# A change to a kernel

A Trainium2 kernel in raw Bass. Each change is traced through the code before it is run; then its result is given, and at the end why.

## The inputs

From the reference program:

~~~python
kernel_name = 'mk_metaformer_d2_conv_nchw512_r4_ae82f1'
~~~

The reference program's inputs, by name, type and shape:

~~~text
x: float32 [8, 128, 24, 24]
L0_conv_wdw: float32 [4, 32, 1, 3, 3]
L0_conv_bdw: float32 [4, 32]
L0_conv_gdw: float32 [4, 32]
L0_conv_bedw: float32 [4, 32]
L0_conv_mdw: float32 [4, 32]
L0_conv_vdw: float32 [4, 32]
L0_conv_ws: float32 [4, 4, 1, 1]
L0_conv_bs: float32 [4]
L0_conv_gs: float32 [4]
L0_conv_bes: float32 [4]
L0_conv_ms: float32 [4]
L0_conv_vs: float32 [4]
L0_conv_wo: float32 [128, 128, 1, 1]
L0_conv_bo: float32 [128]
L0_conv_go: float32 [128]
L0_conv_beo: float32 [128]
L0_conv_mo: float32 [128]
L0_conv_vo: float32 [128]
L0_ffn_gate_w: float32 [128, 8]
L0_ffn_gate_b: float32 [8]
L0_ffn_w1: float32 [8, 128, 512]
L0_ffn_b1: float32 [8, 512]
L0_ffn_w2: float32 [8, 512, 128]
L0_ffn_b2: float32 [8, 128]
L1_conv_conv_w: float32 [128, 8, 3, 3]
L1_conv_bn1_gamma: float32 [128]
L1_conv_bn1_beta: float32 [128]
L1_conv_bn2_gamma: float32 [128]
L1_conv_bn2_beta: float32 [128]
L1_conv_prelu_a: float32 [128]
L1_ffn_gate_w: float32 [128, 8]
L1_ffn_gate_b: float32 [8]
L1_ffn_w1: float32 [8, 128, 512]
L1_ffn_b1: float32 [8, 512]
L1_ffn_w2: float32 [8, 512, 128]
L1_ffn_b2: float32 [8, 128]
~~~

## The kernel

This version passes the check below. Parts that the changes do not touch are left out, as marked.

~~~python
from contextlib import ExitStack
import concourse.bass as bass
from concourse import mybir
F32 = mybir.dt.float32
F16 = mybir.dt.float16
BF16 = mybir.dt.bfloat16
I32 = mybir.dt.int32
ALU = mybir.AluOpType
ACT = mybir.ActivationFunctionType
AX = mybir.AxisListType
P = 128
B, C, H, W = 8, 128, 24, 24
HW = H * W
T = B * HW
NT = T // P
E, F, TOPK = 8, 512, 2
FC = F // P
CQ = C // 4
RATES = (1, 6, 12, 18)
CONV_GROUPS = 16
GI = C // CONV_GROUPS
CH = HW // 2
NCH = T // CH
RH = H // 2
HALF = B // 4
NBATCH = 4
TB = NT // NBATCH
GT = 3
NGRP = NT // GT
GPB = TB // GT
CPB = NCH // NBATCH
SUB = 2
SR = SUB * P
REGION = T + SR
ROW = C + 2
RING = 4
UNROLL = 2 * RING
SLOTS = T * TOPK // SR + E - 1
XS, WS_, HS = 64.0, 64.0, 16.0
LN_EPS_T, LN_EPS_C, BN_EPS = 1e-5, 1e-6, 1e-5
HP, WP = H + 2, W + 2
def metaformer_kernel(nc, t, out):
    x_cm = t["x"].rearrange("b c h w -> c b (h w)")
    x_ic = t["x"].rearrange("(h b) (g c) y x -> h g b c (y x)", b=4, c=CQ)
    out_cm = out.rearrange("b c h w -> c b (h w)")
    with ExitStack() as ctx:
        def sb(name, shape, dt):
            return ctx.enter_context(nc.sbuf_tensor(name, shape, dt))
        def sem(name):
            return ctx.enter_context(nc.semaphore(name))
        ctx.enter_context(nc.allow_non_contiguous_dma(reason="small parameter tables"))
        routed = [nc.dram_tensor(f"routed{l}", (E * REGION + SR, ROW), F32).ap() for l in range(2)]
        expert_out = [nc.dram_tensor(f"expert_out{l}", (TOPK * T, C), F32).ap() for l in range(2)]
        slab_a = sb("slab_a", [P, T], F32)
        slab_t = sb("slab_t", [P, T], F32)
        slab_b = sb("slab_b", [P, T], F32)
        slab_c = sb("slab_c", [P, T], F32)
        slab_d = sb("slab_d", [P, T], F32)
        rows = sb("rows", [P, 2 * TOPK * TB * ROW], F32)
        rows_v = rows[:].rearrange("p (n k t w) -> p n k t w", n=2, k=TOPK, w=ROW)
        w1hi = [sb(f"w1hi{l}", [P, E * F], F16) for l in range(2)]
        w1lo = [sb(f"w1lo{l}", [P, E * F], F16) for l in range(2)]
        w2hi = [sb(f"w2hi{l}", [P, E * F], F16) for l in range(2)]
        w2lo = [sb(f"w2lo{l}", [P, E * F], F16) for l in range(2)]
        b1_cols = sb("b1_cols", [P, 2 * E * FC], F32)
        b2_all = sb("b2_all", [P, 2 * E * C], F32)
        ring_yb = sb("ring_yb", [P, 2, SUB, C], F32)
        tok = slab_t[:].rearrange("p (t c) -> p t c", c=C)
        tok_b = slab_b[:].rearrange("p (t c) -> p t c", c=C)
        tok_c = slab_c[:].rearrange("p (t c) -> p t c", c=C)
        xic = slab_b[:].rearrange("p (g h n) -> p g h n", g=4, h=HALF)
        yic = slab_c[:].rearrange("p (g h n) -> p g h n", g=4, h=HALF)
        sq = slab_d[:, T // 2:T].rearrange("p (g n) -> p g n", g=4)
        ycm = slab_d[:].rearrange("p (b n) -> p b n", b=B)
        std = slab_t[:, T - 2 * HW:T].rearrange("p (q n) -> p q n", n=CH)
        sign_words = B * HP * WP // 2
        signs = slab_d[:, 0:sign_words].bitcast(BF16).rearrange("p (b y x) -> p b y x", b=B, y=HP)
        diag = [w[:, E * F - 9 * P * 2:E * F].bitcast(F32).rearrange("p (t m) -> p t m", m=P)
                for w in (w2lo[1], w1lo[1])]
        b1_rows = w1lo[1][0:2 * E * FC, 1280:1280 + 2 * P].bitcast(F32)
        zrelu = w2hi[1][:, 0:4 * CH].bitcast(F32).rearrange("p (s n) -> p s n", n=CH)
        orelu = [w[:, 4 * CH:4 * CH + 2 * CPB * CH].bitcast(F32) for w in (w2hi[1], w2lo[0])]
        wo_raw = w1hi[1][:, 0:2 * P].bitcast(F32)
        convw = w1hi[1][:, 2 * P:2 * P + 2 * GI * 9].bitcast(F32).rearrange("p (i t) -> p i t", t=9)
        convw_sign = w1hi[1][:, 1024:1024 + GI * 9].bitcast(BF16)
        convw_full = w1hi[1][:, 2048:2048 + 9 * P].bitcast(BF16).rearrange("p (t m) -> p t m", m=P)
        par_rows = w1lo[1][0:40, 0:2 * P].bitcast(F32)
        convw_abs = w1lo[1][:, 512:512 + 2 * GI * 9].bitcast(F32)
        group_mask = w1lo[1][:, 1024:1024 + P].bitcast(BF16)
        ring_rows = slab_c[:, 0:RING * SUB * ROW].rearrange("p (s j w) -> p s j w", j=SUB, w=ROW)
        ring_y = slab_c[:, 2048:2048 + RING * SUB * C].rearrange("p (s j c) -> p s j c", j=SUB, c=C)
        ring_xt = slab_c[:, 3200:3200 + 2 * SR].bitcast(F16).rearrange("p (s k m) -> p s k m", k=2, m=SR)
        ring_h = slab_b[:, 0:2 * FC * SR].rearrange("p (s n) -> p s n", n=FC * SR)
        ring_hhi = slab_b[:, 2048:2048 + FC * SR].bitcast(F16).rearrange("p (s n) -> p s n", n=FC * SR)
        ring_hlo = slab_b[:, 3072:3072 + FC * SR].bitcast(F16).rearrange("p (s n) -> p s n", n=FC * SR)
        ident = sb("ident", [P, P], F32)
        ident16 = sb("ident16", [P, P], F16)
        identb = sb("identb", [P, P], BF16)
        earlier = sb("earlier", [P, P], BF16)
        onesb = sb("onesb", [P, P], BF16)
        onesf = sb("onesf", [1, E], F32)
        block_mean = sb("block_mean", [P, P], F32)
        all_mean = sb("all_mean", [P, P], F32)
        mix = sb("mix", [P, P], F32)
        wo_t = sb("wo_t", [P, P], F32)
        convw_t = sb("convw_t", [P, 9, P], BF16)
        out_row = sb("out_row", [P, TOPK, NT], I32)
        rev = sb("rev", [P, E], F32)
        tile_no = sb("tile_no", [1, SLOTS], F32)
        fill = sb("fill", [P, SUB, ROW], F32)
        ring_meta = sb("ring_meta", [P, RING, SUB, 2], F32)
        ring_b1 = sb("ring_b1", [P, RING, FC], F32)
        par = sb("par", [P, 40], F32)
        wdw = sb("wdw", [P, 4, 9], F32)
        ws_b = sb("ws_b", [P, 4], F32)
        fold = sb("fold", [P, 16], F32)
        gate_w = [sb(f"gate_w{l}", [P, E], F32) for l in range(2)]
        gate_b = [sb(f"gate_b{l}", [P, E], F32) for l in range(2)]
        sums = sb("sums", [P, NT, 6], F32)
        mv = sb("mv", [P, NT, 2], F32)
        rstd = sb("rstd", [P, 2, TB], F32)
        rstdx = sb("rstdx", [P, 2, TB], F32)
        shift = sb("shift", [P, 2, TB], F32)
        prob = sb("prob", [P, TB, E], F32)
        tmp = sb("tmp", [P, TB, E], F32)
        best = sb("best", [P, TOPK, TB, E], F32)
        top = sb("top", [P, TOPK, TB], F32)
        red = sb("red", [P, TB], F32)
        chosen = sb("chosen", [P, TB + 1, E], BF16)
        pos = sb("pos", [P, TB + 1, E], F32)
        carry = sb("carry", [P, E], F32)
        slot_f = sb("slot_f", [P, TOPK, TB], F32)
        slot_ix = sb("slot_ix", [P, 2, TOPK, TB], I32)
        fill_ix = sb("fill_ix", [1, E], I32)
        small = sb("small", [P, 16], F32)
        small_i = sb("small_i", [1, E], I32)
        tab_expert = sb("tab_expert", [1, SLOTS + UNROLL + 1], I32)
        tab_row = sb("tab_row", [1, SLOTS + UNROLL + 1], I32)
        bn_sums = sb("bn_sums", [P, NCH, 6], F32)
        bn1 = sb("bn1", [P, 4], F32)
        bn2 = sb("bn2", [P, 8], F32)
        banks = [ctx.enter_context(nc.psum_tensor(f"bank{i}", [P, 512], F32)) for i in range(8)]
# ... lines 143 to 181 left out
        rows_ready = [sem(f"rows_ready{l}") for l in range(2)]
        scattered = [[sem(f"scattered{l}_{n}") for n in range(2)] for l in range(2)]
        fill_ready = [sem(f"fill_ready{l}") for l in range(2)]
        filled = [sem(f"filled{l}") for l in range(2)]
        table_ready = [sem(f"table_ready{l}") for l in range(2)]
        ld_ring = [sem(f"ld_ring{s}") for s in range(RING)]
        xt_ready = [sem(f"xt_ready{l}") for l in range(2)]
        meta_copied = [sem(f"meta_copied{l}") for l in range(2)]
# ... lines 190 to 197 left out
        y_copied = [sem(f"y_copied{l}") for l in range(2)]
        y_stored = [sem(f"y_stored{s}") for s in range(RING)]
        ld_last = [sem(f"ld_last{u}") for u in range(GPB)]
        ld_y = [[sem(f"ld_y{k}_{n}") for n in range(NBATCH)] for k in range(TOPK)]
        sum_ready = [sem(f"sum_ready{l}") for l in range(2)]
        var1 = sem("var1"); scale1 = sem("scale1"); std1 = sem("std1"); xn1_ready = sem("xn1_ready")
# ... lines 204 to 210 left out
        ENG = mybir.EngineType
        N_TAIL = (SLOTS - 1) // UNROLL * UNROLL
        REST = SLOTS - N_TAIL
        def table_values(engine, table, base, n, most):
            _, values = nc.values_load_multi_w_load_instructions(
                table[0:1, bass.ds(base, n)], engines=[engine], min_val=0, max_val=most,
                skip_runtime_bounds_check_because="the table's entries are clamped to this range")
            return values
        def slot_tiles(s):
            return len(range(s, SLOTS, RING))
        def ring_round(l, base, k):
            return base * (16 // RING) + 16 * (k // RING + l * slot_tiles(k % RING) + 1)
        def stored_round(l, base, k):
            return base * (16 * SUB // RING) + 16 * SUB * (k // RING + l * slot_tiles(k % RING) + 1)
        N_CONSTS = 18
        N_BRANCH, N_PAR = 5 + 5, 5 + 5
        N_SETUP = 1 + 2 + 9
        N_PE = (1, 2)
        BN_ORDER = ((0, 1, 2, 3), (0, 2, 3, 1))
        def normed(h, g):
            before = h * (4 + N_PE[0])
            return before + sum(2 if m < N_PE[h] else 1 for m in BN_ORDER[h][:BN_ORDER[h].index(g) + 1])
        def scatter_goal(n):
            return 16 * TOPK * TB * (n // 2 + 1)
        block = ctx.enter_context(nc.Block())
        @block.sync
        def _(sp):
# ... lines 238 to 258 left out
            def shuffle(h):
                for g in BN_ORDER[h]:
                    sp.wait_ge(bn_ready, normed(h, g))
                    for b in range(4):
                        sp.dma_start(ycm[CQ * g:CQ * g + CQ, 4 * h + b, :],
                                     yic[CQ * b:CQ * b + CQ, g, h, :]).then_inc(ld_ycm[4 * h + b], 16)
            def load_w1(l, slab):
                sp.dma_start(slab[:, 0:E * F].rearrange("p (e f) -> p e f", e=E),
                             t[f"L{l}_ffn_w1"].rearrange("e d f -> d e f")).then_inc(ld_w[l][0], 16)
            def load_w2(l, slab):
                sp.dma_start(slab[:, 0:E * F].rearrange("p (e c d) -> p e c d", e=E, c=FC),
                             t[f"L{l}_ffn_w2"].rearrange("e (c p) d -> p e c d", p=P)).then_inc(ld_w[l][1], 16)
            def load_weights():
                sp.wait_ge(taps_ready, 8 - sum(N_PE))
                sp.wait_ge(dw_ready, 2 * sum(N_PE))
                load_w1(0, slab_b)
                for b in range(B):
                    sp.wait_ge(ld_ycm[b], 64)
                load_w2(0, slab_c)
                sp.wait_ge(z_ready, NCH)
                load_w1(1, slab_d)
            def fill_padding(l):
                sp.wait_ge(fill_ready[l], 1)
                _, ends = nc.values_load_multi_w_load_instructions(
                    fill_ix[0:1, :], engines=[ENG.SP], min_val=0, max_val=E * REGION - SR,
                    skip_runtime_bounds_check_because="a region's rows end at least a slot tile before it does")
                sp.dma_start(routed[l][E * REGION:E * REGION + SR, :].rearrange("(j p) w -> p j w", p=P),
                             fill[:]).then_inc(filled[l], 16)
                for e in range(E):
                    sp.dma_start(routed[l][bass.ds(ends[e], SR), :].rearrange("(j p) w -> p j w", p=P), fill[:])\
                      .then_inc(filled[l], 16)
            def expert_loads(l):
                sp.wait_ge(table_ready[l], 2)
                for n in range(2):
                    sp.wait_ge(scattered[l][n], scatter_goal(NBATCH - 2 + n))
                sp.wait_ge(filled[l], 16 * (E + 1))
                sp.wait_ge(lo_ready[0], 2)
                def step(base, k, row, first):
                    if not first:
                        sp.wait_ge(meta_copied[l], base + (k - RING + 1))
                    sp.dma_start(ring_rows[:, k % RING],
                                 routed[l][bass.ds(row, SR), :].rearrange("(j p) w -> p j w", p=P))\
                      .then_inc(ld_ring[k % RING], 16)
                first_rows = table_values(ENG.SP, tab_row, 0, UNROLL, E * REGION)
                for k in range(UNROLL):
                    step(0, k, first_rows[k], k < RING)
                with sp.Fori(UNROLL, N_TAIL, UNROLL) as i0:
                    row = table_values(ENG.SP, tab_row, i0, UNROLL, E * REGION)
                    for k in range(UNROLL):
                        step(i0, k, row[k], False)
                row = table_values(ENG.SP, tab_row, N_TAIL, REST, E * REGION)
                for k in range(REST):
                    step(N_TAIL, k, row[k], False)
            def load_outputs(l):
                for s in range(RING):
                    sp.wait_ge(y_stored[s], 16 * SUB * (l + 1) * slot_tiles(s))
                pieces = [(k, n) for n in range(NBATCH) for k in range(TOPK)]
                for k, n in pieces if l == 0 else sorted(pieces)[:-1]:
                    src = expert_out[l][k * T + n * TB * P:k * T + (n + 1) * TB * P, :]
                    sp.dma_start((tok_b, tok_c)[k][:, n * TB:(n + 1) * TB, :],
                                 src.rearrange("(t p) c -> p t c", p=P)).then_inc(ld_y[k][n], 16)
                if l == 1:
                    for m in range(GPB):
                        u = NGRP - GPB + m
                        src = expert_out[1][T + u * GT * P:T + (u + 1) * GT * P, :]
                        sp.dma_start(tok_c[:, u * GT:(u + 1) * GT, :],
                                     src.rearrange("(t p) c -> p t c", p=P)).then_inc(ld_last[m], 16)
# ... lines 326 to 335 left out
            expert_loads(1)
            load_outputs(1)
            for b, images in ((0, 2), (2, 2), (4, 2), (6, 1), (7, 1)):
                sp.wait_ge(out_ready, -(-(b + images) * HW // (GT * P)))
                sp.dma_start(out_cm[:, b:b + images, :],
                             slab_a[:, b * HW:(b + images) * HW].rearrange("p (b n) -> p b n", b=images))\
                  .then_inc(stored, 16)
            sp.wait_ge(stored, 16 * 5)
        @block.gpsimd
        def _(pool):
            count = [0]
            def const(ins):
                ins.then_inc(consts, 1)
                count[0] += 1
            pool.memset(block_mean[:], 0.0).then_inc(mean_blocks, 1)
            for b in range(4):
                pool.wait_ge(mean_blocks, 1 + b)
                pool.memset(block_mean[CQ * b:CQ * b + CQ, CQ * b:CQ * b + CQ], 1.0 / C).then_inc(mean_blocks, 1)
            pool.wait_ge(mean_blocks, 5)
            for m in (ident, ident16, identb):
                const(pool.memset(m[:], 0.0))
            const(pool.memset(earlier[:], 1.0))
            pool.wait_ge(consts, 4)
            for m in (ident, ident16, identb):
                const(pool.affine_select(out=m[:], in_=m[:], compare_op=ALU.not_equal, fill=1.0, base=0,
                                         pattern=[[-1, P]], channel_multiplier=1))
            const(pool.affine_select(out=earlier[:], in_=earlier[:], compare_op=ALU.is_gt, fill=0.0, base=0,
                                     pattern=[[1, P]], channel_multiplier=-1))
            const(pool.memset(onesb[:], 1.0))
            const(pool.memset(all_mean[:], 1.0 / C))
            const(pool.memset(onesf[:], 1.0))
            const(pool.memset(chosen[:], 0.0))
            for k in range(TOPK):
                const(pool.iota(out_row[:, k, :], pattern=[[P, NT]], base=k * T, channel_multiplier=1))
            const(pool.iota(rev[:], pattern=[[-1, E]], base=E, channel_multiplier=0,
                            allow_small_or_imprecise_dtypes=True))
            const(pool.iota(tile_no[:], pattern=[[1, SLOTS]], base=0, channel_multiplier=0,
                            allow_small_or_imprecise_dtypes=True))
            const(pool.memset(fill[:, :, 0:C + 1], 0.0))
            const(pool.iota(fill[:, :, C + 1].bitcast(I32), pattern=[[P, SUB]], base=TOPK * T, channel_multiplier=1))
            assert count[0] == N_CONSTS
            for i, name in enumerate(("bdw", "gdw", "bedw", "mdw", "vdw")):
                pool.dma_start(par_rows[4 * i:4 * i + 4, :].rearrange("r (b c) -> r b c", b=4),
                             t["L0_conv_" + name].unsqueeze(1).to_broadcast([4, 4, CQ])).then_inc(ld_branch, 16)
            for i, name in enumerate(("bs", "gs", "bes", "ms", "vs")):
                pool.dma_start(par_rows[20 + i:21 + i, :].rearrange("r (c o) -> r c o", o=4),
                             t["L0_conv_" + name].rearrange("(a b o) -> a b o", a=1, b=1)
                             .to_broadcast([1, CQ, 4])).then_inc(ld_branch, 16)
            for l in range(2):
                pool.dma_start(b1_rows[l * E * FC:(l + 1) * E * FC, :],
                             t[f"L{l}_ffn_b1"].rearrange("e (c p) -> (e c) p", p=P)).then_inc(ld_b1, 16)
            for g in range(4):
                pool.dma_start(ws_b[CQ * g:CQ * g + CQ, :],
                             t["L0_conv_ws"][:, g:g + 1, 0, 0].rearrange("o g -> g o").to_broadcast([CQ, 4]))\
                  .then_inc(ld_ws, 16)
            pool.wait_ge(consts, N_CONSTS)
            gm = group_mask.rearrange("p (g i) -> p g i", i=GI)
            pool.affine_select(out=gm, in_=onesb[:].rearrange("p (g i) -> p g i", i=GI), compare_op=ALU.is_ge,
                               fill=0.0, base=0, pattern=[[-GI, CONV_GROUPS], [0, GI]],
                               channel_multiplier=1).then_inc(mask_ready, 1)
            pool.wait_ge(mask_ready, 1)
            pool.affine_select(out=gm, in_=gm, compare_op=ALU.is_ge, fill=0.0, base=GI - 1,
                               pattern=[[GI, CONV_GROUPS], [0, GI]], channel_multiplier=-1).then_inc(mask_ready, 1)
            def scatter_rows(l):
                for n in range(NBATCH):
                    pool.wait_ge(rows_ready[l], n + 1)
                    for j in range(TB):
                        for k in range(TOPK):
                            pool.indirect_dma_start(
                                routed[l], bass.IndirectOffsetOnAxis(ap=slot_ix[:, n % 2, k, j:j + 1], axis=0),
                                rows_v[:, n % 2, k, j, :], None, bounds_check=E * REGION - 1,
                                oob_is_err=False).then_inc(scattered[l][n % 2], 16)
            def scatter_outputs(l):
                def step(i, s, bound):
                    pool.wait_ge(y_copied[l], i + 1)
                    pool.sem_inc(scatter_turn, 1)
                    for j in range(SUB):
                        pool.indirect_dma_start(
                            expert_out[l],
                            bass.IndirectOffsetOnAxis(ap=ring_meta[:, s, j, 1:2].bitcast(I32), axis=0),
                            ring_y[:, s, j, :], None, bounds_check=bound,
                            oob_is_err=False).then_inc(y_stored[s], 16)
                with pool.register(f"last_row{l}") as last_row:
                    pool.reg_mov(last_row, TOPK * T - 1)
                    bound = pool.snap(last_row)
                    with pool.Fori(0, N_TAIL, UNROLL) as i0:
                        for k in range(UNROLL):
                            step(i0 + k, k % RING, bound)
                    for k in range(REST):
                        step(N_TAIL + k, k, bound)
            scatter_rows(0)
            scatter_outputs(0)
            pool.memset(slab_d[:, 0:sign_words], 0.0).then_inc(signs_zero, 1)
            scatter_rows(1)
            scatter_outputs(1)
        @block.scalar
        def _(sc):
            for b in range(4):
                sc.dma_start(wdw[CQ * b:CQ * b + CQ, :, :],
                             t["L0_conv_wdw"].rearrange("g c a y x -> c g (a y x)")).then_inc(ld_wdw, 16)
            def prepare_0():
                sc.wait_ge(setup_var, 1)
                nc.scalar.activation(fold[:, 8:15], fold[:, 0:7], ACT.Sqrt).then_inc(setup_sqrt, 1)
                sc.wait_ge(prep_t, 2)
                nc.scalar.activation(wo_t[:], banks[5][:, 0:P], ACT.Copy).then_inc(setup_act, 1)
                sc.wait_ge(ld_conv, 16)
                nc.scalar.activation(convw_sign.rearrange("p (i t) -> p i t", t=9), convw, ACT.Sign)\
                  .then_inc(setup_act, 1)
            def prepare_1():
                for k in range(3):
                    sc.wait_ge(convw_tp, k + 1)
                    nc.scalar.activation(convw_t[:, 3 * k:3 * k + 3, :],
                                         banks[4 + k][:].bitcast(BF16)[:, 0:3 * P].rearrange("p (t m) -> p t m", m=P),
                                         ACT.Copy).then_inc(setup_act, 1)
            def norm_half(h):
                for q in (2 * h, 2 * h + 1):
                    c0 = (q % 2) * CH
                    sc.wait_ge(centred, q + 1)
                    nc.scalar.activation(sq[:, :, c0:c0 + CH], xic[:, :, h, c0:c0 + CH], ACT.Square)\
                      .then_inc(sq_ready, 1)
            def norm_half_end(h):
                for q in (2 * h, 2 * h + 1):
                    sc.wait_ge(vare_ready, q + 1)
                    nc.scalar.activation(std[:, q, :], std[:, q, :], ACT.Sqrt).then_inc(std_ready, 1)
            def bn(h, g):
                if h == 0:
                    sc.wait_ge(par_ready, 1)
                if g < N_PE[h]:
                    for r in range(2):
                        sc.wait_ge(dw_ready, 2 * N_PE[0] * h + 2 * g + r + 1)
                        nc.scalar.activation(yic[:, g, h, r * CH:r * CH + CH], bank_dw[r][:, 0:CH], ACT.Relu,
                                             bias=par[:, 8 + g:9 + g], scale=par[:, 4 + g:5 + g]).then_inc(bn_ready, 1)
                else:
                    sc.wait_ge(taps_ready, (4 - N_PE[0]) * h + g - N_PE[h] + 1)
                    nc.scalar.activation(yic[:, g, h, :], yic[:, g, h, :], ACT.Relu,
                                         bias=par[:, 8 + g:9 + g], scale=par[:, 4 + g:5 + g]).then_inc(bn_ready, 1)
            def mix_batch(n):
                def z(j):
                    sc.wait_ge(z_ready, j + 1)
                    if j >= 2:
                        sc.wait_ge(o_ready, j - 1)
                    nc.scalar.activation(zrelu[:, j % 2, :], bank_z[j % 2][:, 0:CH], ACT.Relu,
                                         bias=par[:, 22:23], scale=par[:, 21:22]).then_inc(zr_ready, 1)
                def o(j):
                    sc.wait_ge(o_ready, j + 1)
                    at = slice((j % CPB) * CH, (j % CPB + 1) * CH)
                    nc.scalar.activation(orelu[n % 2][:, at], bank_o[j % 2][:, 0:CH], ACT.Relu,
                                         bias=par[:, 27:28], scale=par[:, 26:27]).then_inc(or_ready, 1)
                z(CPB * n)
                if n >= 2:
                    sc.wait_ge(stream[0], n - 1)
                for j in range(CPB * n, CPB * n + CPB):
                    if j + 1 < CPB * n + CPB:
                        z(j + 1)
                    o(j)
            def copy_tokens(l, n):
                for u in range(GPB * n, GPB * n + GPB):
                    sc.wait_ge(tp_ready[l], u + 1)
                    nc.scalar.activation(slab_t[:, u * GT * P:(u + 1) * GT * P], bank_tp[u % 2][:, 0:GT * P],
                                         ACT.Copy).then_inc(tok_ready[l], 1)
            def route_batch(l, n):
# ... lines 497 to 501 left out
                nc.scalar.activation(prob[:], prob[:], ACT.Exp).then_inc(lg_exp[l], 1)
                r = rows_v[:, n % 2]
                if n >= 2:
                    sc.wait_ge(scattered[l][n % 2], scatter_goal(n - 2))
                sc.wait_ge(tok_scale[l], n + 1)
                for j in range(TB):
# ... lines 508 to 513 left out
            def weights_high(l, k):
                src, dst = (((slab_b, w1hi[0]), (slab_c, w2hi[0])), ((slab_d, w1hi[1]), (slab_b, w2hi[1])))[l][k]
                sc.wait_ge(ld_w[l][k], 16)
                if l == 1 and k == 0:
                    sc.wait_ge(tp_ready[0], NGRP)
                nc.scalar.activation(dst[:], src[:, 0:E * F], ACT.Copy, scale=WS_).then_inc(hi_ready[l], 1)
            def experts(l):
                def step(base, k, first):
                    half = FC * SR // 2
                    def gelu(c):
                        q = c // 2
                        if c % 2 == 0:
                            sc.wait_ge(h_ready[l], 2 * base + (2 * k + q + 1))
                            if not (first and k < 2):
                                sc.wait_ge(hlo_ready[l], 2 * base + (2 * k + q - 3))
                        ins = nc.scalar.activation(ring_h[:, k % 2, c * SR:(c + 1) * SR],
                                                   bank_h[k % 2][q][:, (c % 2) * SR:(c % 2 + 1) * SR], ACT.Gelu,
                                                   bias=ring_b1[:, k % RING, c:c + 1], scale=1.0 / (XS * WS_))
                        if c % 2 == 1:
                            ins.then_inc(gelu_ready[l], 1)
                    def high(q):
                        sc.wait_ge(gelu_ready[l], 2 * base + (2 * k + q + 1))
                        if not (first and k < 2):
                            sc.wait_ge(y_ready[l], base + (k - 1))
                        nc.scalar.activation(ring_hhi[:, k % 2, q * half:(q + 1) * half],
                                             ring_h[:, k % 2, q * half:(q + 1) * half], ACT.Copy, scale=HS)\
                          .then_inc(hhi_ready[l], 1)
                    gelu(0)
                    gelu(1)
                    gelu(2)
                    high(0)
                    gelu(3)
                    high(1)
                for k in range(UNROLL):
                    step(0, k, True)
                with sc.Fori(UNROLL, N_TAIL, UNROLL) as i0:
                    for k in range(UNROLL):
                        step(i0, k, False)
                for k in range(REST):
                    step(N_TAIL, k, False)
            def norm_tokens():
                for n in range(NBATCH):
# ... lines 556 to 584 left out
            def prelu_batch(n):
                cols = slice(CPB * n * CH, CPB * (n + 1) * CH)
                sc.wait_ge(u_ready, n + 1)
                nc.scalar.activation(slab_c[:, cols], slab_b[:, cols], ACT.Relu, bias=bn2[:, 3:4])\
                  .then_inc(relu_ready, 1)
                sc.wait_ge(relu_ready, n + 1)
                nc.scalar.activation(slab_c[:, cols], slab_c[:, cols], ACT.Identity, bias=bn2[:, 6:7],
                                     scale=bn2[:, 5:6]).then_inc(prelu_ready, 1)
# ... lines 593 to 630 left out
        def _(v):
            chain = [0]
            def link(ins):
                chain[0] += 1
                ins.then_inc(dve, 1)
                v.wait_ge(dve, chain[0])
            def mark(ins):
                chain[0] += 1
                ins.then_inc(dve, 1)
                return chain[0]
            TT, TS, STT = v.tensor_tensor, v.tensor_scalar, v.scalar_tensor_tensor
            nw = GI * 9
            def fold_variances():
                v.wait_ge(prep_t, 1)
                link(v.tensor_copy(par[:, 0:35], banks[6][:, 0:35]))
                link(v.tensor_copy(b1_cols[:], banks[6][:, 64:64 + 2 * E * FC]))
                for a, b, c in ((0, 4, 16), (4, 5, 24), (5, 6, 29)):
                    m = mark(TS(fold[:, a:b], par[:, c:c + b - a], BN_EPS, None, ALU.add))
                v.wait_ge(dve, m)
                v.wait_ge(ld_conv, 16)
                link(v.bn_stats(small[:, 0:6], convw.rearrange("p i t -> p (i t)")))
                link(v.bn_aggr(small[:, 6:8], small[:, 0:6]))
                TS(fold[:, 6:7], small[:, 7:8], nw / (nw - 1.0), None, ALU.mult).then_inc(setup_var, 1)
            def diagonals(g):
                v.wait_ge(consts, N_CONSTS)
                v.wait_ge(ld_wdw, 64)
                for k in range(9):
                    TS(diag[g][:, k, :], ident[:], wdw[:, g, k:k + 1], None, ALU.mult).then_inc(diag_ready, 1)
            def fold_norms():
                v.wait_ge(setup_var, 1)
# ... lines 661 to 663 left out
                def col(a, w):
                    return par[:, a:a + w]
# ... lines 666 to 675 left out
            def prepare_0():
                v.wait_ge(ld_ws, 64)
                link(v.tensor_reduce(convw_abs[:, 0:CQ], ident[:].rearrange("p (g c) -> p c g", g=4), AX.X, ALU.add))
                TT(mix[:].rearrange("p (c o) -> p c o", o=4), convw_abs[:, 0:CQ].unsqueeze(2).to_broadcast([P, CQ, 4]),
                   ws_b[:].unsqueeze(1).to_broadcast([P, CQ, 4]), ALU.mult).then_inc(setup_dve, 1)
                v.wait_ge(ld_gate, 64)
                v.wait_ge(prep_t, 3)
                for l in range(2):
                    TT(gate_w[l][:], gate_w[l][:], banks[7][:, l * E:(l + 1) * E], ALU.subtract)\
                      .then_inc(setup_dve, 1)
            def prepare_1():
                v.wait_ge(mask_ready, 2)
                v.wait_ge(setup_act, 2)
                for k in range(9):
                    src = convw_sign.rearrange("p (i t) -> p i t", t=9)[:, :, k]
                    TT(convw_full[:, k, :].rearrange("p (g i) -> p g i", i=GI),
                       src.unsqueeze(1).to_broadcast([P, CONV_GROUPS, GI]),
                       group_mask.rearrange("p (g i) -> p g i", i=GI), ALU.mult).then_inc(setup_dve, 1)
                v.wait_ge(setup_dve, 1)
                link(TS(convw_abs, convw.rearrange("p i t -> p (i t)"), small[:, 6:7], None, ALU.subtract))
                link(v.tensor_reduce(small[:, 8:9], convw_abs, AX.X, ALU.add, apply_absolute_value=True))
                link(TS(bn2[:, 4:5], small[:, 8:9], fold[:, 6:7], 1.0 / nw, ALU.mult, ALU.mult))
            def norm_half(h):
                for q in (2 * h, 2 * h + 1):
                    c0 = (q % 2) * CH
                    xq = xic[:, :, h, c0:c0 + CH]
                    v.wait_ge(mean_ready, q + 1)
                    TT(xq, xq, bank_stat[q % 2][:, 0:CH].unsqueeze(1).to_broadcast([P, 4, CH]), ALU.subtract)\
                      .then_inc(centred, 1)
            def norm_half_end(h):
                for q in (2 * h, 2 * h + 1):
                    v.wait_ge(var_ready, q + 1)
                    TS(std[:, q, :], bank_stat[q % 2][:, 0:CH], LN_EPS_C, None, ALU.add).then_inc(vare_ready, 1)
                for q in (2 * h, 2 * h + 1):
                    c0 = (q % 2) * CH
                    xq = xic[:, :, h, c0:c0 + CH]
                    v.wait_ge(std_ready, q + 1)
                    link(v.reciprocal(std[:, q, :], std[:, q, :]))
                    v.wait_ge(sq_ready, q + 1)
                    TT(xq, xq, std[:, q, :].unsqueeze(1).to_broadcast([P, 4, CH]), ALU.mult).then_inc(xn_ready, 1)
            def taps_half(h):
# ... lines 717 to 722 left out
                for n, k, g in steps:
# ... lines 724 to 727 left out
                    if n == 0:
                        last[g] = mark(TS(yv, xv, wdw[:, g, k:k + 1], None, ALU.mult))
                        continue
                    v.wait_ge(dve, last[g])
# ... lines 732 to 736 left out
            def add_batch(l, n):
                cols = slice(CPB * n * CH, CPB * (n + 1) * CH)
                if l == 0:
                    v.wait_ge(ld_x, 64)
                    v.wait_ge(or_ready, CPB * (n + 1))
                    term = orelu[n % 2]
                else:
                    v.wait_ge(prelu_ready, n + 1)
                    term = slab_c[:, cols]
                TT(slab_a[:, cols], slab_a[:, cols], term, ALU.add).then_inc(stream[l], 1)
            def token_stats(tiles, eps, ready=None):
                for j in tiles:
                    if ready and j % GT == 0:
                        v.wait_ge(ready, j // GT + 1)
                    m = mark(v.bn_stats(sums[:, j, :], tok[:, j, :]))
                v.wait_ge(dve, m)
                for j in tiles:
                    m = mark(v.bn_aggr(mv[:, j, :], sums[:, j, :]))
                v.wait_ge(dve, m)
                return TS(rstd[:, tiles[0] // TB % 2], mv[:, tiles[0]:tiles[-1] + 1, 1], eps, None, ALU.add)
            def route_batch(l, n, add_next):
                tiles = list(range(TB * n, TB * n + TB))
# ... lines 759 to 763 left out
                link(v.reciprocal(rs, rs))
                link(TS(rstdx[:, n % 2], rs, XS, None, ALU.mult))
                STT(out=shift[:, n % 2], in0=mv[:, TB * n:TB * n + TB, 0], scalar=-1.0, in1=rstdx[:, n % 2],
                    op0=ALU.mult, op1=ALU.mult).then_inc(tok_scale[l], 1)
# ... lines 768 to 778 left out
                link(TT(prob[:], prob[:], over_e(red[:]), ALU.mult))
                for k in range(TOPK):
                    link(v.tensor_reduce(top[:, k, :], prob[:], AX.X, ALU.max))
                    link(TT(tmp[:], prob[:], over_e(top[:, k, :]), ALU.is_equal))
# ... lines 783 to 787 left out
                TT(chosen[:, 0:TB, :], best[:, 0], best[:, 1], ALU.add).then_inc(chosen_ready[l], 1)
                r = rows_v[:, n % 2]
                v.wait_ge(xhi_ready[l], n + 1)
                hi = r[:, 0, :, 0:C // 2].bitcast(F16)
                link(TT(r[:, 0, :, C // 2:C].bitcast(F16), r[:, 1, :, 0:C], hi, ALU.subtract))
                m = mark(v.tensor_copy(r[:, 1, :, 0:C].bitcast(F16), r[:, 0, :, 0:C].bitcast(F16)))
                for k in range(TOPK):
                    m = mark(v.tensor_copy(r[:, k, :, C], top[:, k, :]))
                    m = mark(v.tensor_copy(r[:, k, :, C + 1].bitcast(I32), out_row[:, k, TB * n:TB * n + TB]))
# ... lines 797 to 801 left out
                link(v.tensor_copy(carry[:], pos[:, TB, :]))
                for k in range(TOPK):
                    link(TT(tmp[:], best[:, k], pos[:, 0:TB, :], ALU.mult))
                    link(v.tensor_reduce(slot_f[:, k, :], tmp[:], AX.X, ALU.add))
                v.tensor_copy(slot_ix[:, n % 2], slot_f[:]).then_inc(rows_ready[l], 1)
            def route_start(l):
                link(TS(carry[:], rev[:], -float(REGION), float(E * REGION), ALU.mult, ALU.add))
            def make_table(l):
                v.tensor_copy(fill_ix[0:1, :], carry[0:1, :]).then_inc(fill_ready[l], 1)
                s0 = small[0:1, :]
                v.wait_ge(fill_ready[l], 1)
                link(STT(out=s0[:, 0:E], in0=rev[0:1, :], scalar=float(REGION), in1=carry[0:1, :],
                         op0=ALU.mult, op1=ALU.add))
                link(TS(s0[:, 0:E], s0[:, 0:E], float(SR - 1 - E * REGION), None, ALU.add))
                link(v.tensor_copy(small_i[:], s0[:, 0:E]))
                link(TS(small_i[:], small_i[:], 8, None, ALU.arith_shift_right))
                link(v.tensor_copy(s0[:, 0:E], small_i[:]))
                link(v.tensor_tensor_scan(s0[:, E:2 * E], onesf[0:1, :], s0[:, 0:E], 0.0, ALU.mult, ALU.add))
                link(TS(s0[:, 0:E], s0[:, 0:E], -float(SR), float(REGION), ALU.mult, ALU.add))
                ge = slab_b[0:1, E * F:E * F + SLOTS * E].rearrange("p (i e) -> p i e", e=E)
                g2 = slab_c[0:1, E * F:E * F + SLOTS * E].rearrange("p (i e) -> p i e", e=E)
# ... lines 823 to 827 left out
                link(v.tensor_reduce(rowf, g2, AX.X, ALU.add))
                link(STT(out=rowf, in0=tile_no[:], scalar=float(SR), in1=rowf, op0=ALU.mult, op1=ALU.add))
                link(TS(rowf, rowf, float(E * REGION), None, ALU.min))
                v.tensor_copy(tab_row[:, 0:SLOTS], rowf).then_inc(table_ready[l], 1)
                v.wait_ge(table_ready[l], 1)
                link(v.tensor_reduce(rowf, ge, AX.X, ALU.add))
                link(TS(rowf, rowf, float(E - 1), None, ALU.min))
                v.tensor_copy(tab_expert[:, 0:SLOTS], rowf).then_inc(table_ready[l], 1)
            def weights_low(l, k):
                src, hi, lo = (((slab_b, w1hi[0], w1lo[0]), (slab_c, w2hi[0], w2lo[0])),
                               ((slab_d, w1hi[1], w1lo[1]), (slab_b, w2hi[1], w2lo[1])))[l][k]
                v.wait_ge(hi_ready[l], k + 1)
                STT(out=lo[:], in0=src[:, 0:E * F], scalar=WS_, in1=hi[:], op0=ALU.mult,
                    op1=ALU.subtract).then_inc(lo_ready[l], 1)
            def experts(l):
                def copy_xt(base, k, e):
                    v.wait_ge(xt_ready[l], base + (k + 1))
                    v.tensor_copy(ring_b1[:, k % RING, :], b1_cols[:, bass.ds(e * FC + l * E * FC, FC)])
                    v.tensor_copy(ring_xt[:, k % 2], bank_xt[k % 2][:].bitcast(F16)[:, 0:2 * SR]
                                  .rearrange("p (k m) -> p k m", k=2)).then_inc(xt_copied[l], 1)
                def copy_meta(base, k, first):
                    if first:
                        v.wait_ge(xt_ready[l], base + (k + 1))
                    else:
                        v.wait_ge(y_stored[k % RING], stored_round(l, base, k - RING))
                    v.tensor_copy(ring_meta[:, k % RING], ring_rows[:, k % RING, :, C:ROW]).then_inc(meta_copied[l], 1)
                def low(base, k, q):
                    half = FC * SR // 2
                    at = slice(q * half, (q + 1) * half)
                    v.wait_ge(hhi_ready[l], 2 * base + (2 * k + q + 1))
                    STT(out=ring_hlo[:, k % 2, at], in0=ring_h[:, k % 2, at], scalar=HS,
                        in1=ring_hhi[:, k % 2, at], op0=ALU.mult, op1=ALU.subtract).then_inc(hlo_ready[l], 1)
                def bias_y(base, k, e):
                    v.wait_ge(y_ready[l], base + (k + 1))
                    STT(out=ring_yb[:, k % 2],
                        in0=bank_y[k % 2][:, 0:SUB * C].rearrange("p (j c) -> p j c", j=SUB),
                        scalar=1.0 / (WS_ * HS),
                        in1=b2_all[:, bass.ds(e * C + l * E * C, C)].unsqueeze(1).to_broadcast([P, SUB, C]),
                        op0=ALU.mult, op1=ALU.add).then_inc(y_biased[l], 1)
                def gate_y(base, k):
                    v.wait_ge(y_biased[l], base + (k + 1))
                    for j in range(SUB):
                        ins = TS(ring_y[:, k % RING, j, :], ring_yb[:, k % 2, j, :], ring_meta[:, k % RING, j, 0:1],
                                 None, ALU.mult)
                    ins.then_inc(y_copied[l], 1)
                def step(base, k, first, last, e):
                    ahead = not (last and k + 2 >= REST)
                    if ahead:
                        copy_xt(base, k + 2, e[k + 2])
                    more = not (last and k + 1 >= REST)
                    if more:
                        low(base, k + 1, 0)
                    bias_y(base, k, e[k])
                    if more:
                        low(base, k + 1, 1)
                    gate_y(base, k)
                    if ahead:
                        copy_meta(base, k + 2, first and k + 2 < RING)
                v.wait_ge(table_ready[l], 2)
                v.wait_ge(ld_b2, 32)
                e = table_values(ENG.DVE, tab_expert, 0, UNROLL + 2, E - 1)
                for k in range(2):
                    copy_xt(0, k, e[k])
                    copy_meta(0, k, True)
                for q in range(2):
                    low(0, 0, q)
                for k in range(UNROLL):
                    step(0, k, True, False, e)
                with v.Fori(UNROLL, N_TAIL, UNROLL) as i0:
                    e = table_values(ENG.DVE, tab_expert, i0, UNROLL + 2, E - 1)
                    for k in range(UNROLL):
                        step(i0, k, False, False, e)
                e = table_values(ENG.DVE, tab_expert, N_TAIL, REST, E - 1)
                for k in range(REST):
                    step(N_TAIL, k, False, True, e)
            def add_output(l, k, n):
                cols = slice(n * TB * C, (n + 1) * TB * C)
                v.wait_ge(ld_y[k][n], 16 * (l + 1))
                return TT(slab_t[:, cols], slab_t[:, cols], (slab_b, slab_c)[k][:, cols], ALU.add)
            def sum_batch(l, n):
                link(add_output(l, 0, n))
                add_output(l, 1, n).then_inc(sum_ready[l], 1)
            def norm_tokens():
                def stats(n):
                    sum_batch(0, n)
                    v.wait_ge(sum_ready[0], n + 1)
                    token_stats(list(range(TB * n, TB * n + TB)), LN_EPS_C).then_inc(var1, 1)
# ... lines 915 to 928 left out
                link(v.bn_aggr(bn1[:, 0:2], bn_sums[:, 0:NGRP, :]))
                TS(bn1[:, 2:3], bn1[:, 1:2], BN_EPS, None, ALU.add).then_inc(bn1_var, 1)
                v.wait_ge(bn1_std, 1)
                link(v.reciprocal(bn1[:, 2:3], bn1[:, 2:3]))
# ... lines 933 to 941 left out
                link(TT(bn2[:, 2:3], bn2[:, 2:3], bn2[:, 4:5], ALU.mult))
                TS(bn2[:, 2:3], bn2[:, 2:3], BN_EPS, None, ALU.add).then_inc(bn2_var, 1)
                v.wait_ge(bn2_std, 1)
                link(v.reciprocal(bn2[:, 2:3], bn2[:, 2:3]))
# ... lines 946 to 951 left out
            def prelu_batch(n):
                cols = slice(CPB * n * CH, CPB * (n + 1) * CH)
                STT(out=slab_b[:, cols], in0=slab_b[:, cols], scalar=bn2[:, 2:3], in1=slab_c[:, cols],
                    op0=ALU.mult, op1=ALU.add).then_inc(u_ready, 1)
                v.wait_ge(u_ready, n + 1)
                link(STT(out=slab_a[:, cols], in0=slab_b[:, cols], scalar=par[:, 34:35], in1=slab_a[:, cols],
                         op0=ALU.mult, op1=ALU.add))
# ... lines 959 to 971 left out
            add_batch(0, 1)
            route_batch(0, 0, False)
            route_batch(0, 1, False)
            prepare_1()
            add_batch(0, 2)
            add_batch(0, 3)
            route_batch(0, 2, False)
            weights_low(0, 0)
            route_batch(0, 3, False)
            make_table(0)
            weights_low(0, 1)
# ... lines 983 to 1007 left out
        def _(pe):
# ... lines 1009 to 1022 left out
            def prepare_1():
                pe.wait_ge(setup_dve, N_SETUP)
                for k in range(3):
                    for m in range(3):
                        ins = tr(banks[4 + k][:].bitcast(BF16)[:, m * P:(m + 1) * P], convw_full[:, 3 * k + m, :],
                                 identb[:])
                    ins.then_inc(convw_tp, 1)
            def norm_half(h):
                pe.wait_ge(ld_xic[h], 16 * 4)
                if h == 0:
                    pe.wait_ge(mean_blocks, 5)
                for q in (2 * h, 2 * h + 1):
                    c0 = (q % 2) * CH
                    if q >= 2:
                        pe.wait_ge(vare_ready, q - 1)
                    for g in range(4):
                        ins = mm(bank_stat[q % 2][:, 0:CH], block_mean[:], xic[:, g, h, c0:c0 + CH],
                                 start=(g == 0), stop=(g == 3))
                    ins.then_inc(mean_ready, 1)
            def norm_half_end(h):
                for q in (2 * h, 2 * h + 1):
                    c0 = (q % 2) * CH
                    pe.wait_ge(centred, q + 1)
                    pe.wait_ge(sq_ready, q + 1)
                    for g in range(4):
                        ins = mm(bank_stat[q % 2][:, 0:CH], block_mean[:], sq[:, g, c0:c0 + CH],
                                 start=(g == 0), stop=(g == 3))
                    ins.then_inc(var_ready, 1)
# ... lines 1051 to 1071 left out
                def z(j):
                    b, r = j // 2, j % 2
                    pe.wait_ge(ld_ycm[b], 64)
                    if j >= 2:
                        pe.wait_ge(zr_ready, j - 1)
                    if j == 0:
                        pe.wait_ge(vare_ready, 4)
                    mm(bank_z[j % 2][:, 0:CH], mix[:], ycm[:, b, r * CH:r * CH + CH], start=True, stop=True)\
                        .then_inc(z_ready, 1)
                def o(j):
                    pe.wait_ge(zr_ready, j + 1)
                    if j >= 2:
                        pe.wait_ge(or_ready, j - 1)
                    pe.wait_ge(bn_ready, normed(0, 0) if n < 2 else normed(1, 1))
                    mm(bank_o[j % 2][:, 0:CH], wo_t[:], zrelu[:, j % 2, :], start=True, stop=True)\
                        .then_inc(o_ready, 1)
# ... lines 1088 to 1092 left out
            def transpose_batch(l, n):
                pe.wait_ge(stream[l], n + 1)
                for u in range(GPB * n, GPB * n + GPB):
                    if u >= 2:
                        pe.wait_ge(tok_ready[l], u - 1)
                    for m in range(GT):
                        i = u * GT + m
                        xv = slab_a[:, i * P:(i + 1) * P]
                        tr(bank_tp[u % 2][:, m * P:(m + 1) * P], xv, ident[:])
                        ins = mm(bank_lg[:, i * E:(i + 1) * E], xv, gate_w[l][:], start=True, stop=True)
                    ins.then_inc(tp_ready[l], 1)
            def rank_batch(l, n):
                pe.wait_ge(chosen_ready[l], n + 1)
                flat = chosen[:].rearrange("p t e -> p (t e)")
                mm(bank_rk[:, 0:(TB + 1) * E], earlier[:], flat, start=True, stop=False)
                for j in range(TB):
                    n_after = TB - j
                    ins = mm(bank_rk[:, (j + 1) * E:(TB + 1) * E].rearrange("p (t e) -> p t e", e=E), onesb[:],
                             chosen[:, j:j + 1, :].to_broadcast([P, n_after, E]), start=False, stop=(j == TB - 1))
                ins.then_inc(rank_ready[l], 1)
            def experts(l):
# ... lines 1114 to 1118 left out
                def early(base, k, n=2):
                    return isinstance(base, int) and base + k < n
                def turn(base, k):
                    pe.wait_ge(ld_ring[k % RING], ring_round(l, base, k))
                    if not early(base, k):
                        pe.wait_ge(xt_copied[l], base + (k - 1))
                    for part in range(2):
                        for j in range(SUB):
                            src = ring_rows[:, k % RING, j, part * C // 2:(part + 1) * C // 2].bitcast(F16)
                            at = part * SR + j * P
                            ins = tr(bank_xt[k % 2][:].bitcast(F16)[:, at:at + P], src, ident16[:])
                    ins.then_inc(xt_ready[l], 1)
                def hidden(base, k, e):
                    pe.wait_ge(xt_copied[l], base + (k + 1))
                    xhi, xlo = ring_xt[:, k % 2, 0, :], ring_xt[:, k % 2, 1, :]
                    for c in range(FC):
# ... lines 1135 to 1137 left out
                        at = bass.ds(e * F + c * P, P)
                        hv = bank_h[k % 2][q][:, (c % 2) * SR:(c % 2 + 1) * SR]
                        mm(hv, w1hi[l][:, at], xhi, start=True, stop=False)
                        mm(hv, w1hi[l][:, at], xlo, start=False, stop=False)
                        ins = mm(hv, w1lo[l][:, at], xhi, start=False, stop=True)
                        if c % 2 == 1:
                            ins.then_inc(h_ready[l], 1)
                def output(base, k, e):
# ... lines 1146 to 1149 left out
                    for j in range(SUB):
                        h = [slice(c * SR + j * P, c * SR + j * P + P) for c in range(FC)]
                        for c in range(FC):
                            if j == 0 and c % 2 == 0:
                                pe.wait_ge(hhi_ready[l], 2 * base + (2 * k + c // 2 + 1))
                            mm(yv[j], ring_hhi[:, k % 2, h[c]], w2hi[l][:, w[c]], start=(c == 0), stop=False)
                            mm(yv[j], ring_hhi[:, k % 2, h[c]], w2lo[l][:, w[c]], start=False, stop=False)
                        for c in range(FC):
                            if j == 0 and c % 2 == 0:
                                pe.wait_ge(hlo_ready[l], 2 * base + (2 * k + c // 2 + 1))
                            ins = mm(yv[j], ring_hlo[:, k % 2, h[c]], w2hi[l][:, w[c]], start=False, stop=(c == FC - 1))
                    ins.then_inc(y_ready[l], 1)
                e = table_values(ENG.PE, tab_expert, 0, UNROLL + 1, E - 1)
                turn(0, 0)
                turn(0, 1)
                hidden(0, 0, e[0])
                for k in range(UNROLL):
                    turn(0, k + 2)
                    hidden(0, k + 1, e[k + 1])
                    output(0, k, e[k])
                with pe.Fori(UNROLL, N_TAIL, UNROLL) as i0:
                    e = table_values(ENG.PE, tab_expert, i0, UNROLL + 1, E - 1)
                    for k in range(UNROLL):
                        turn(i0, k + 2)
                        hidden(i0, k + 1, e[k + 1])
                        output(i0, k, e[k])
                e = table_values(ENG.PE, tab_expert, N_TAIL, REST, E - 1)
                for k in range(REST):
                    if k + 2 < REST:
                        turn(N_TAIL, k + 2)
                    if k + 1 < REST:
                        hidden(N_TAIL, k + 1, e[k + 1])
                    output(N_TAIL, k, e[k])
            def norm_tokens():
                for u in range(NGRP):
# ... lines 1185 to 1248 left out
_INS = ["x",
# ... lines 1250 to 1254 left out
def kernel(**inputs):
    import numpy as _np
    import concourse.bacc as _bacc
    from concourse import mybir as _mybir
    from concourse.bass_utils import run_bass_kernel_spmd as _run
    nc = _bacc.Bacc("TRN2", target_bir_lowering=False, num_devices=1)
    arrays, args = {}, {}
    for name in _INS:
        a = _np.ascontiguousarray(inputs[name])
        arrays[f"in_{name}_dram"] = a
        args[name] = nc.dram_tensor(f"in_{name}_dram", a.shape, _mybir.dt.from_np(a.dtype), kind="ExternalInput").ap()
    out = nc.dram_tensor("out_0_dram", (B, C, H, W), F32, kind="ExternalOutput").ap()
# ... lines 1267 to 1270 left out
~~~

## The check

Each version is built for the chip and then run in the instruction-level simulator with its race detector on. The run must end, and the outputs must be finite and agree with the reference within bounds. A version can fail by a data race, a semaphore race, a deadlock, NaN or inf, wrong values, a read of memory that it has not written, or a refusal by the build. The simulator fills memory that was never written with NaN and refuses most reads of bytes that still belong to an earlier tile.

## Change 1, to the kernel above

~~~diff
--- before.py
+++ after.py
@@ -50,7 +50,7 @@
             return ctx.enter_context(nc.semaphore(name))
         ctx.enter_context(nc.allow_non_contiguous_dma(reason="small parameter tables"))
         routed = [nc.dram_tensor(f"routed{l}", (E * REGION + SR, ROW), F32).ap() for l in range(2)]
-        expert_out = [nc.dram_tensor(f"expert_out{l}", (TOPK * T, C), F32).ap() for l in range(2)]
+        expert_out = [nc.dram_tensor(f"expert_out{l}", (TOPK * T + SR, C), F32).ap() for l in range(2)]
         slab_a = sb("slab_a", [P, T], F32)
         slab_t = sb("slab_t", [P, T], F32)
         slab_b = sb("slab_b", [P, T], F32)
@@ -403,26 +403,21 @@
                         for k in range(TOPK):
                             pool.indirect_dma_start(
                                 routed[l], bass.IndirectOffsetOnAxis(ap=slot_ix[:, n % 2, k, j:j + 1], axis=0),
-                                rows_v[:, n % 2, k, j, :], None, bounds_check=E * REGION - 1,
-                                oob_is_err=False).then_inc(scattered[l][n % 2], 16)
+                                rows_v[:, n % 2, k, j, :], None).then_inc(scattered[l][n % 2], 16)
             def scatter_outputs(l):
-                def step(i, s, bound):
+                def step(i, s):
                     pool.wait_ge(y_copied[l], i + 1)
                     pool.sem_inc(scatter_turn, 1)
                     for j in range(SUB):
                         pool.indirect_dma_start(
                             expert_out[l],
                             bass.IndirectOffsetOnAxis(ap=ring_meta[:, s, j, 1:2].bitcast(I32), axis=0),
-                            ring_y[:, s, j, :], None, bounds_check=bound,
-                            oob_is_err=False).then_inc(y_stored[s], 16)
-                with pool.register(f"last_row{l}") as last_row:
-                    pool.reg_mov(last_row, TOPK * T - 1)
-                    bound = pool.snap(last_row)
-                    with pool.Fori(0, N_TAIL, UNROLL) as i0:
-                        for k in range(UNROLL):
-                            step(i0 + k, k % RING, bound)
-                    for k in range(REST):
-                        step(N_TAIL + k, k, bound)
+                            ring_y[:, s, j, :], None).then_inc(y_stored[s], 16)
+                with pool.Fori(0, N_TAIL, UNROLL) as i0:
+                    for k in range(UNROLL):
+                        step(i0 + k, k % RING)
+                for k in range(REST):
+                    step(N_TAIL + k, k)
             scatter_rows(0)
             scatter_outputs(0)
             pool.memset(slab_d[:, 0:sign_words], 0.0).then_inc(signs_zero, 1)
~~~

### Trace

1. The diff, hunk by hunk.
 - `expert_out{l}` grows from `TOPK * T` to `TOPK * T + SR` rows, DRAM only.
 - `scatter_rows` loses `bounds_check=E * REGION - 1` and `oob_is_err=False`; it touches `routed[l]`, `slot_ix` and `scattered[l][n % 2]`.
 - `scatter_outputs` loses the `bound` argument, the `last_row` register, its `reg_mov` and its `snap`, and the bounds check on `expert_out[l]`. Increments of `y_stored[s]` stay.

2. Sizes. T = 8·576 = 4608, TOPK·T = 9216, SR = 256, REGION = 4864, E·REGION = 38912. SLOTS = 9216/256 + 8 − 1 = 43. N_TAIL = 42//8·8 = 40 and REST = 3. The new `expert_out` has 9472 rows, 0 to 9471. SBUF does not grow.

3. Can a `scatter_rows` index leave `routed`? `route_start` sets `carry` to `rev * -REGION + E*REGION`; with `rev` = 8 − e this is e·4864. An expert receives at most T = 4608 rows, as the two choices of a token are meant to differ. The highest possible slot is 7·4864 + 4607 = 38655, below 38912 and inside the 39168 rows. Part of `route_batch` is left out, but the passing version would lose a row through its check if a slot went over. The removed check drops nothing needed here.

4. Can a `scatter_outputs` index leave `expert_out`? Real rows carry `out_row`, `iota(... pattern=[[P, NT]], base=k * T, channel_multiplier=1)`: the maximum is 4608 + 35·128 + 127 = 9215. Padding rows carry `iota(fill[:, :, C + 1] ... pattern=[[P, SUB]], base=TOPK * T, channel_multiplier=1)`: 9216 + 128·j + p, from 9216 to 9471. The last one is the new last row, so no access is out of bounds.

5. Does any slot read a row of `routed` without an index in it? `fill_padding` writes 256 rows from `ends[e]` and 256 rows at E·REGION, and `expert_loads` waits `filled[l] >= 16 * (E + 1)`. A last tile of an expert ends fewer than 256 rows past its end, and an unused slot is clamped to row E·REGION. All these rows are written first.

6. Do the new rows reach a result? `load_outputs` reads up to k·T + (n+1)·TB·P = 4608 + 4608 = 9216, exclusive, and the `ld_last` loads also end at 9216. The trash rows are never read, so unwritten bytes and wrong values there cannot reach `out`. Padding rows also hold gate 0.0 from `memset(fill[:, :, 0:C + 1], 0.0)`, and `gate_y` multiplies by it; ordinary padding writes 0.

7. Register removal. `last_row` was only the source of `bound`. `Fori(0, N_TAIL, UNROLL)` still runs 0, 8, ..., 32 and the tail slots 40, 41, 42 use ring slots 0, 1, 2. No wait went with the removed block: `wait_ge(y_copied[l], i + 1)` and `sem_inc(scatter_turn, 1)` remain. Each slot still adds 2·16 to `y_stored[s]`, which is what `stored_round` expects.

8. Who else writes the trash rows? Formerly indices above 9215 were dropped. Now every padding row lands. Within one scatter, the 128 partitions of column j have different rows, since consecutive padding positions hold consecutive indices; a repeat within one DMA does not occur. A full unused slot writes 9216 to 9343 with one j and 9344 to 9471 with the other.
 Across slots the same numbers return: each expert's padding starts at 9216, and every unused slot carries the whole set. Used slots number the sum of ceil(n_e/256). With n_e summing to 9216, an unused count of zero needs nearly every expert to overshoot a tile by very little; commonly several of the 43 slots are unused and adjacent at the end. Even without them, different experts' last tiles share row 9216 and up, but these may lie many slots apart.

9. Are adjacent unused slots ordered, for example slots 41 and 42? Slot 41's two scatters are issued after `y_copied[l] >= 42`, with increments of `y_stored[1]`. Slot 42 waits only for `y_copied[l] >= 43`, set by VectorE's `gate_y`, and increments `y_stored[2]`. The pool never waits on `y_stored`.
 An indirect order could come through `copy_meta`, which waits `y_stored[k % RING]` for round k − RING. Before `gate_y` of slot 42, `copy_meta` for slot 42 has waited for slot 38; no `copy_meta` for 45 exists. So slot 42 is behind slots up to 38 only, and 39, 40, 41 may still be in flight. In a middle trip, k = 20 is likewise behind 16 and, through `copy_meta(k + 2)` of step 19, behind 17; 18 and 19 are not ordered with it.

10. Does the shared queue close it? The Trainium skill's DMA page says two DMAs through one engine and queue may start in order but a later one may finish before an earlier write, and that only the completion semaphore orders them. So two writes to rows 9216 to 9471 of one `expert_out[l]` are unordered. Equal zero data makes the stored result harmless, but it does not supply an order for a race detector. `sem_inc(scatter_turn, 1)` is an increment at issue and waits for no data; any other use would be in omitted lines, and the printed code has no wait on it.

11. Did the passing version have that overlap? No: its indices to 9215 are each one (k, token) pair, so its in-flight scatters were disjoint, and padding never landed. In `routed`, scatter rows and fill rows are disjoint too. The overlap is new.

12. Weighing. Bounds, counts, values and initialisation close. The remaining fault is write against write on the trash rows of `expert_out`, between neighbouring padding slots. It needs two padded tiles within about three slots, which the unused tail slots normally give. The doubt is whether the detector resolves indirect destinations by row and counts same-queue writes; if it does not, the version passes, since nothing reads these rows. The forecast is a data race.

Verdict before the run: it fails with a data race (chance of passing: 45 in 100).

### Result

The version failed with a data race.

~~~text
RaceCondition: Single-core race (core 0)
WRITE(expert_out0) without proper synchronization with prior op WRITE(expert_out0) that updates y_stored2 to 320, but this WRITE only waited on y_stored2 >= 288. Both are SDMA packets (numbered per (queue, engine) ring, over the whole run, in the order their producers registered them): prior is packet #165 on SWDGE queue 0 (qPoolDynamic) engine 13; current is packet #166 on SWDGE queue 0 (qPoolDynamic) engine 0: different SDMA engines of one queue, and nothing but a waited semaphore orders packets across engines. Remedy: wait the earlier DMA's semaphore before issuing the later one, or keep ev [cut]
Prior Instruction I-1007 :  PL DMACopy out=[dt.float32@expert_out0_set:[[128, 9472], [1, 128]]] in=[dt.float32@slab_c_set+2688:[[4608, 128], [1, 128]], dt.int32@ring_meta_set+11:[[16, 128], [1, 1]], R[Pool_last_index_1005]] queue=qPoolDynamic mode=Copy oob_is_err=True cce_op=AluOpType.bypass single_packet=False ant_dge_precooked=False  update:S[y_stored2]+=16
Current Instruction I-1014 :  PL DMACopy out=[dt.float32@expert_out0_set:[[128, 9472], [1, 128]]] in=[dt.float32@slab_c_set+2816:[[4608, 128], [1, 128]], dt.int32@ring_meta_set+13:[[16, 128], [1, 1]], R[Pool_last_index_1012]] queue=qPoolDynamic mode=Copy oob_is_err=True cce_op=AluOpType.bypass single_packet=False ant_dge_precooked=False  update:S[y_stored3]+=16
~~~

## Trying a fix

Step 9 found it. The slab and meta offsets put I-1007 at ring slot 2, j=1, and I-1014 at ring slot 3, j=0. Count 320 is tile 38; only `copy_meta`'s 288, tile 34, was waited. Before each tile's scatters, Pool needs the previous tile's `y_stored` completion. The message is cut.

~~~diff
--- before.py
+++ after.py
@@ -406,6 +406,8 @@
                                 rows_v[:, n % 2, k, j, :], None).then_inc(scattered[l][n % 2], 16)
             def scatter_outputs(l):
-                def step(i, s):
-                    pool.wait_ge(y_copied[l], i + 1)
+                def step(base, k):
+                    s = k % RING
+                    pool.wait_ge(y_stored[(k - 1) % RING], stored_round(l, base, k - 1))
+                    pool.wait_ge(y_copied[l], base + (k + 1))
                     pool.sem_inc(scatter_turn, 1)
                     for j in range(SUB):
@@ -416,7 +418,7 @@
                 with pool.Fori(0, N_TAIL, UNROLL) as i0:
                     for k in range(UNROLL):
-                        step(i0 + k, k % RING)
+                        step(i0, k)
                 for k in range(REST):
-                    step(N_TAIL + k, k)
+                    step(N_TAIL, k)
             scatter_rows(0)
             scatter_outputs(0)
~~~

Each tile now waits for both earlier scatters, so reused rows 9216 to 9471 are ordered, transitively, across all tiles. Within a tile the padding indices differ. At k=0 the formula gives 0 or 320 on entering layers 0 and 1, both already reached, and 64 at base 8. The tail gives 320 for tile 39 and 352 for tile 40 in layer 0. The waits concern DMAs already issued, so no deadlock follows. Any omitted use of `scatter_turn` would leave a small risk. Chance of passing: 88 in 100.

The patched version passed the check.

The pass confirms that waiting for the previous tile's `y_stored` orders the writes to the shared rows; the patched version was not run on a chip. The patch cures the race but adds more order than needed: tiles full of real rows hold disjoint indices, yet they wait too, so scatters of neighbouring tiles no longer overlap. The larger `expert_out` and the removed checks stay. Whether omitted lines use `scatter_turn` remains unseen.

## Why change 1 failed

The deciding rule, from the message and the Trainium skill's DMA page: a shared queue does not order DMAs across engines; a waited completion semaphore does. Before the change, `bounds_check=bound` with `oob_is_err=False` dropped every padding row, so the scatters that landed had disjoint rows and needed no order. By the printed code a chip's output would be unharmed even with the fault: `load_outputs` stops before row 9216, and the trash rows are never read.

The trace in hindsight. The forecast was right. Steps 8 and 9 decided it, and step 10 added that the queue gives no order. The example in step 9, slots 41 and 42, is not the pair reported, but the same arithmetic covers slot 38 and, likely, slot 39. Slot 38 is likely a partly filled tile, because two full padding tiles would differ in their j = 1 and j = 0 rows.

Step 8 guessed how many slots are unused, since the routing counts are not printed, step 3 leaned on the partly left-out `route_batch`, and step 10 did not see whether `scatter_turn` has other uses. The failing run settles step 12's doubt about same-queue writes on different engines. Row resolution is likely, since earlier scatters with the same whole-tensor pattern were not reported first. The patched version passed with the trash rows still written.

To carry over. When a bounds check that dropped padding rows is replaced by trash rows, check whether two scatters in flight can write the same trash row, and which completion wait orders them.
